# A change to a kernel

A Trainium2 kernel in raw Bass. Each change is traced through the code before it is run; then its result is given, and at the end why.

## The inputs

From the reference program:

~~~python
kernel_name = 'mk_flamingo_gated_d1_seqx_r2_c6c78f'
~~~

The reference program's inputs, by name, type and shape:

~~~text
x: float32 [8, 512, 512]
ctx_1024: float32 [8, 512, 512]
g_xattn: float32 [1]
g_ffn: float32 [1]
L0_xattn_Wq: float32 [512, 512]
L0_xattn_Wk: float32 [512, 512]
L0_xattn_Wv: float32 [512, 512]
L0_xattn_Wo: float32 [512, 512]
L0_xattn_bo: float32 [512]
L0_ffn_gate_w: float32 [512, 8]
L0_ffn_Wu: float32 [8, 512, 128]
L0_ffn_Wv: float32 [8, 512, 128]
L0_ffn_Wo: float32 [8, 128, 512]
~~~

## The kernel

This version passes the check below. Parts that the changes do not touch are left out, as marked.

~~~python
import concourse.bass as bass
from concourse import mybir
from contextlib import ExitStack
F32 = mybir.dt.float32
F16 = mybir.dt.float16
U32 = mybir.dt.uint32
ALU = mybir.AluOpType
ACT = mybir.ActivationFunctionType
AXX = mybir.AxisListType.X
P = 128
XS = 16.0
WS = 256.0
EPS = 1e-5
LN_CHAIN = 6
class Count:
    def __init__(self, value=0):
        self.value = value
    def take(self, n=1):
        now = self.value
        self.value = now + n
        return now
def since(eng, sem, count):
    if count > 0:
        eng.wait_ge(sem, count)
LN_CONSTANTS = (0.25, -0.5, XS)
def layernorm_factors(pool, link, stats, work, cst, rs, nb, n):
# ... lines 27 to 29 left out
    pool.tensor_tensor(d, col(1), col(4), ALU.subtract)
    pool.tensor_tensor(s, col(1), col(4), ALU.add)
    link(pool.tensor_tensor(m2, col(2), col(5), ALU.add))
    pool.tensor_tensor(a, d, d, ALU.mult)
    pool.tensor_scalar(m2, m2, 1.0 / n, EPS, ALU.mult, ALU.add)
    link(pool.tensor_scalar(s, s, -0.5, None, ALU.mult))
    link(pool.tensor_tensor(a, a, quarter, ALU.mult))
    link(pool.tensor_tensor(v, a, m2, ALU.add))
    link(pool.tensor_tensor(y, v, neg_half, ALU.pow))
    link(pool.tensor_tensor(rs, y, scale, ALU.mult))
    return pool.tensor_tensor(nb, s, rs, ALU.mult)
# ... lines 41 to 72 left out
def layer(nc, x, ctx_in, g1, wq, wk, wv, wo, bo, g2, gate_w, wu, wvf, wof, out, C):
    B, S, D = x.shape
    E, _, R = wu.shape
    HD = 64
    KC = D // P
    TT = S // P
    K = 2
# ... lines 80 to 86 left out
    UR = 2 * P
    ROWS = B * S
    REGION = UR + ROWS
    BE = ROWS // UR
    UNITS = ROWS * K // UR + E - 1
    HEAD = 8
    ROW = HEAD + 2 * D
    RING, XG = 6, 3
# ... lines 95 to 99 left out
    table = nc.dram_tensor("expert_rows", (E * REGION + P, ROW // 2), U32, kind="Internal").ap()
# ... lines 101 to 105 left out
    with ctx:
        sb = lambda name, shape, dt=F32: ctx.enter_context(nc.sbuf_tensor(name, shape, dt))
        ps = lambda name, shape, dt=F32: ctx.enter_context(nc.psum_tensor(name, shape, dt))
        sem = lambda name: ctx.enter_context(nc.semaphore(name))
# ... lines 110 to 127 left out
        Ph = sb("Ph", [P, 2, TT, S], F16)
# ... lines 129 to 131 left out
        second = sb("second_norm", [P, RING * ROW + 4 * D + 2 * D + 4 * D], F16)
        at = Count()
        take = lambda n: second[:, at.take(n):at.value]
        rows = take(RING * ROW).rearrange("p (s c) -> p s c", c=ROW)
        head = rows[:, :, 0:HEAD].bitcast(F32)
        row_part = lambda n, a: rows[:, n % RING, HEAD + a * D:HEAD + (a + 1) * D]
        row_words = rows.bitcast(U32)
        X2 = take(4 * D).bitcast(F32).rearrange("p (k d) -> p k d", k=2)
        xn2 = take(2 * D).bitcast(F32)
        x2T = take(4 * D).rearrange("p (k a c n) -> p k a c n", k=2, a=2, c=KC)
# ... lines 142 to 160 left out
        Wg = (sb("fg_hi", [P, KC, E], F16), sb("fg_lo", [P, KC, E], F16))
        lg = sb("lg", [P, TT, E])
        top = sb("top", [P, TT, 8])
        idx = sb("idx", [P, TT, 8], U32)
        idf = sb("idf", [P, TT, K])
        gap = sb("gap", [P, TT])
        gexp = sb("gexp", [P, TT])
        den = sb("den", [P, TT])
        w12 = sb("w12", [P, TT, K])
        chosen = sb("chosen", [P, TT, K, E])
        both = sb("both", [P, TT, E], F16)
        rk = sb("rank_counts", [P, TT + 1, E])
        rank = sb("rank", [P, TT, E])
        place = sb("place", [P, TT, K, E])
# ... lines 175 to 183 stand in the diff
        ids = sb("row_numbers", [P, 2, K], U32)
        wsel = sb("unit_weights", [P, 4, K])
        wu_s = sb("unit_scales", [P, 2, K])
# ... lines 187 to 194 stand in the diff
        ucmp = p32[:, E * BE:E * BE + UNITS * E].rearrange("p (u e) -> p u e", e=E)
        ucmp2 = p32[:, E * BE + UNITS * E:E * BE + 2 * UNITS * E].rearrange("p (u e) -> p u e", e=E)
        spare = p32[:, E * BE + 2 * UNITS * E:4 * S]
        th, s32 = spare[:, 0:UR], spare[:, UR:2 * UR]
        sT = [spare[:, (2 + a) * UR:(3 + a) * UR].bitcast(F16) for a in range(2)]
        xg = heads[:, 0:XG * K * ROW].rearrange("p (r k c) -> p r k c", r=XG, k=K)
        xg_words = xg.rearrange("p r k c -> p (r k) c").bitcast(U32).rearrange("p (r k) c -> p r k c", k=K)
        xg_head = xg[:, :, :, 0:HEAD].rearrange("p r k c -> p (r k) c").bitcast(F32)
        uT = heads[:, XG * K * ROW:XG * K * ROW + 8 * D].rearrange("p (r a n) -> p r a n", r=2, a=2)
        y_sb = heads[:, XG * K * ROW + 8 * D:XG * K * ROW + 16 * D].bitcast(F32) \
            .rearrange("p (r k d) -> p r k d", r=2, k=K)
        ST = ps("ST", [P, 2, S])
        MX = ps("MX", [P, 2, S])
        PV = ps("PV", [P, 2, 4, P])
        G = ps("G", [P, 2, S])
        U, Vp = MX[:, 0, 0:UR], MX[:, 1, 0:UR]
# ... lines 211 to 228 left out
        chain = sem("vector_chain")
# ... lines 230 to 255 left out
        gw_ld = sem("gate_w_loaded")
        gw_hi = sem("gate_w_hi_written")
        gw_ready = sem("gate_w_ready")
        tanh2_done = sem("f_gate_tanh_done")
        gap_ready = sem("logit_gap_ready")
        exp_ready = sem("gap_exp_ready")
        both_ready = sem("choices_ready")
        outsider_ready = sem("outsider_places_ready")
        outsider_st = sem("outsider_numbers_stored")
        pos_ready = sem("places_ready")
        scattered = [[sem(f"rows_scattered{r}{h}") for h in range(2)] for r in range(2)]
        fw_ld = [sem(f"f_weights_loaded{k}") for k in range(3)]
        fw_hi = sem("f_weight_hi_written")
        fw_lo = sem("f_weight_lo_written")
# ... lines 270 to 275 stand in the diff
        w_sel = sem("unit_scales_ready")
        ids_ready = sem("unit_row_numbers_ready")
        u_filled, v_filled = sem("u_filled"), sem("v_filled")
        tanh_ready, a_done, s_done = sem("tanh_ready"), sem("u_bank_free"), sem("v_bank_free")
        s_hi, s_lo = sem("sT_hi_written"), sem("sT_lo_written")
        y_filled, y_taken = sem("y_tiles_done"), sem("y_tiles_taken")
        added = [sem(f"results_added{r}") for r in range(2)]
        QK_DMAS = 12
        STEPS = B * 4
        PIECES = [(n, e) for n in "uvo" for e in range(0, E, 2)]
        def slot_and_use(g):
            return g % 4, g // 4 + 1
        def spans(w):
            slots = [(TT * w + t) % RING for t in range(TT)]
            cut = slots.index(0) if 0 in slots[1:] else 0
# ... lines 291 to 296 left out
        def _(sp):
# ... lines 298 to 317 left out
            def load_residual(n):
                k = n % 2
                since(sp, x2_st[k], n // 2 * 16)
                since(sp, xn2_ready, 2 * (n - 1))
# ... lines 322 to 333 left out
            def load_piece(i):
                n, e = PIECES[i]
                k = i % 3
                since(sp, fw_st[k], i // 3 * 16)
                if i == 2:
                    sp.wait_ge(w_ready, 3)
                dst = f_raw[k].rearrange("p (c r) -> p c r", r=R if n != "o" else D)
                src = {"u": wu, "v": wvf}[n].rearrange("e d r -> (e d) r")[e * D:(e + 2) * D] if n != "o" \
                    else wof.rearrange("e r d -> (e r) d")[e * R:(e + 2) * R]
                sp.dma_start(dst, src.rearrange("(c p) r -> p c r", p=P)).then_inc(fw_ld[k], 16)
            def store_piece(i):
                n, e = PIECES[i]
                sp.wait_ge(fw_lo, i + 1)
                sp.dma_start(fw_dram[n][:, :, e:e + 2, :].rearrange("p a e d -> p a (e d)"),
# ... lines 348 to 353 stand in the diff
                sp.dma_start(stage[n][:], w.rearrange("(c p) n -> p c n", p=P)).then_inc(w_ld[n], 16)
            sp.dma_start(tgbo[:], bo.rearrange("(a n) -> a n", a=1).to_broadcast([P, D])).then_inc(const_ld, 16)
            sp.dma_start(gate[:, 0:1], g1.rearrange("(a n) -> a n", a=1).to_broadcast([P, 1])).then_inc(const_ld, 16)
            sp.dma_start(gate2[:, 0:1], g2.rearrange("(a n) -> a n", a=1).to_broadcast([P, 1])).then_inc(const_ld, 16)
            sp.dma_start(g_stage[:], gate_w.rearrange("(c p) e -> p c e", p=P)).then_inc(gw_ld, 16)
            sp.wait_ge(w_ready, 1)
            sp.dma_start(stage["o"][:], wo.rearrange("(c p) n -> p c n", p=P)).then_inc(w_ld["o"], 16)
            sp.wait_ge(zero_ready, 1)
            zeros = Pl[:].rearrange("p h t s -> p (h t s)")[:, 0:K * ROW].bitcast(U32).unsqueeze(1).to_broadcast([P, E, K * ROW // 2])
            sp.dma_start(table[0:E * REGION].rearrange("(e r) c -> e r c", e=E)[:, 0:UR].rearrange("e (p k) c -> p e (k c)", k=K),
                         zeros).then_inc(prefix_st, 16)
            sp.wait_ge(init_done, 2)
            arrange(-2)
# ... lines 367 to 400 left out
                        sp.wait_ge(fw_st[1], len(PIECES) // 3 * 16)
                        sp.wait_ge(fw_st[2], len(PIECES) // 3 * 16)
                        load_split(n)
                if g == STEPS - 2:
                    sp.wait_ge(filled, use["k", STEPS - 3] + 1)
                    load_split("o")
            for b in range(B):
                for j in range(4):
                    step(b, j)
            for g in range(STEPS, STEPS + 5):
                if g < STEPS + 4:
                    load_residual(g - 4)
                turn(g - 5)
# ... lines 414 to 420 stand in the diff
                    sp.wait_ge(scattered[r][h], B // 2 * 2 * K * 16)
            def unit_rows(s):
                r = s % XG
                if s >= XG:
                    sp.wait_ge(m_filled, 2 * (s - XG) + 2)
                    sp.wait_ge(w_sel, s - XG + 1)
                    sp.wait_ge(ids_ready, s - XG + 1)
                first = sp.value_load(unit_off[0:1, s:s + 1], min_val=0, max_val=E * REGION - UR)
                sp.dma_start(xg_words[:, r], table[bass.ds(first, UR), :].rearrange("(p k) c -> p k c", k=K)) \
                    .then_inc(rows_ld[r], 16)
            for s in range(UNITS):
# ... lines 432 to 438 stand in the diff
            def link(ins):
                ins.then_inc(pool_chain, 1)
                pool.wait_ge(pool_chain, links.take() + 1)
            def hold():
                since(pool, held, holds.value)
                nc.gpsimd.tensor_tensor(junk[:], C["ones32"][:, 0:1], C["ones32"][:, 0:1], ALU.mult).then_inc(held, 1)
                holds.take()
            def factors(b):
                pool.wait_ge(stats_ready, (b + 1) * TT)
                layernorm_factors(nc.gpsimd, link, stats, work, C["ln"], rs[:], nb[:], D).then_inc(ln_ready, 1)
            def factors2(n):
                k = n % 2
                pool.wait_ge(x2_stat, n + 1)
                v, y, r_, b_ = (ln2[:, k, i:i + 1] for i in range(4))
                link(nc.gpsimd.tensor_scalar(v, mv[:, k, 1:2], EPS, None, ALU.add))
                link(nc.gpsimd.tensor_tensor(y, v, C["ln"][:, 1, 0:1], ALU.pow))
                link(nc.gpsimd.tensor_scalar(r_, y, XS, None, ALU.mult))
                nc.gpsimd.tensor_scalar(b_, mv[:, k, 0:1], r_, -1.0, ALU.mult, ALU.mult).then_inc(ln2_ready, 1)
            def add_bias(n):
                k = n % 2
                pool.wait_ge(x2_ld[k], (n // 2 + 1) * 16)
                nc.gpsimd.tensor_tensor(X2[:, k, :], X2[:, k, :], tgbo[:], ALU.add).then_inc(xb_ready, 1)
            def row_lo(n):
                pool.wait_ge(xn2_ready, 2 * n + 2)
                nc.gpsimd.tensor_tensor(row_part(n, 1), xn2, row_part(n, 0), ALU.subtract).then_inc(row_split, 1)
            def scatter(w, h):
                pool.wait_ge(pos_ready, w + 1)
                hold()
                for t in (2 * h, 2 * h + 1):
                    for k in range(K):
                        c = t * K + k
# ... lines 470 to 481 stand in the diff
            factors(0)
            nc.gpsimd.memset(V[:, :, :, :, HD:HD + 1], 1.0).then_inc(init_done, 1)
            nc.gpsimd.memset(Pl[:], 0.0).then_inc(zero_ready, 1)
            pool.wait_ge(xn_ready, TT)
            factors(1)
            pool.wait_ge(tanh_done, 1)
            nc.gpsimd.tensor_scalar(tgbo[:], tgbo[:], gate[:, 1:2], None, ALU.mult).then_inc(tgbo_ready, 1)
            pool.wait_ge(tgbo_ready, 1)
            pool.wait_ge(prefix_st, 16)
            def step(b, j):
                g = 4 * b + j
                if g >= 5:
                    factors2(g - 5)
                if b:
                    add_bias(g - 4)
                for hh in range(2):
                    hd = b * HB + 2 * j + hh
                    for c in (2, 3):
                        pool.wait_ge(ph_ready, hd * 4 + c + 1)
                        nc.gpsimd.tensor_tensor(Pl[:, hh, c, :], P32[:, c, :], Ph[:, hh, c, :],
                                                ALU.subtract).then_inc(pl_pool, 1)
                    if hh == 0:
                        if g >= 5:
# ... lines 505 to 512 stand in the diff
                for j in range(4):
                    step(b, j)
            for g in range(STEPS, STEPS + 7):
                if g < STEPS + 5:
                    factors2(g - 5)
                if g < STEPS + 4:
                    add_bias(g - 4)
                if g < STEPS + 5:
                    row_lo(g - 5)
                if g % 4 == 2:
                    scatter(g // 4 - 2, 0)
# ... lines 524 to 540 stand in the diff
                        .then_inc(added[s % 2], 16)
            for s in range(UNITS):
                unit(s)
        @block.scalar
        def _(act):
            def bank(name):
                return G[:, use[name] % 2, :]
            def hi_part(name, dst, scale):
                act.wait_ge(filled, use[name] + 1)
                src = bank(name)
                if dst.shape[-1] != S:
                    src = src.rearrange("p (c n) -> p c n", c=dst.shape[1])
                nc.scalar.activation(dst, src, ACT.Copy, scale=scale).then_inc(hi_done, 1)
            def normalise(n):
# ... lines 555 to 560 left out
            def exps(hd, hh, *which):
                for c in which:
                    act.wait_ge(st_filled, hd * 4 + c + 1)
                    since(act, pl_vec if c < 2 else pl_pool, hd * 2 + c % 2 - 1)
                    nc.scalar.activation(P32[:, c, :], ST[:, c % 2, :], ACT.Exp,
                                         scale=0.125 / SC2).then_inc(p_ready, 1)
                    since(act, pv_done, hd - 1)
# ... lines 568 to 587 left out
            def normalise2(n):
                k = n % 2
                act.wait_ge(ln2_ready, n + 1)
                since(act, row_split, n)
# ... lines 592 to 653 left out
                    side(ahead + 1)
            for b in range(B):
                for j in range(4):
                    step(b, j)
            for g in range(STEPS, STEPS + 6):
                if g < STEPS + 4:
                    hi_part(("oT", g - 4), oT[0][:], 1.0)
                if g < STEPS + 5:
                    normalise2(g - 5)
                if g % 4 == 1:
                    gap_exp(g // 4 - 2)
            def unit_hi(s):
                act.wait_ge(m_filled, 2 * s + 1)
                nc.scalar.activation(uT[:, s % 2, 0, :], turned_f[0], ACT.Copy).then_inc(t_hi, 1)
# ... lines 668 to 674 stand in the diff
                                         scale=wu_s[:, r, k:k + 1]).then_inc(y_taken, 1)
            unit_hi(0)
            for s in range(UNITS):
                act.wait_ge(u_filled, s + 1)
                nc.scalar.activation(th, U, ACT.Tanh, scale=0.5 / (XS * WS)).then_inc(tanh_ready, 1)
                if s < UNITS - 1:
                    unit_hi(s + 1)
                act.wait_ge(s_done, s + 1)
                since(act, y_filled, (s - 1) * K)
                nc.scalar.activation(sT[0][:, s % 2 * UR:(s % 2 + 1) * UR], s32, ACT.Copy).then_inc(s_hi, 1)
                if s:
                    results(s - 1)
            results(UNITS - 1)
        @block.vector
        def _(dve):
            links = Count(0)
            def link(ins):
                ins.then_inc(chain, 1)
                dve.wait_ge(chain, links.take() + 1)
            def bank(name):
                return G[:, use[name] % 2, :]
            def lo_part(name, dst, hi_view, scale):
# ... lines 697 to 700 left out
                nc.vector.scalar_tensor_tensor(out=dst, in0=src, scalar=scale, in1=hi_view,
                                               op0=ALU.mult, op1=ALU.subtract).then_inc(evacuated, 1)
# ... lines 703 to 706 left out
            def row_max(n, k, odd):
                dve.wait_ge(mx_filled, n + 1)
                nc.vector.tensor_reduce(out=mx[:, k // TT, k % TT:k % TT + 1], in_=MX[:, (k + odd) % 2, :], axis=AXX,
                                        op=ALU.max).then_inc(mx_taken, 1)
            def negate(n):
                dve.wait_ge(mx_taken, n)
                nc.vector.tensor_scalar(mneg[:], mx[:].rearrange("p h t -> p (h t)"), -1.0 / SC2, SHIFT,
                                        ALU.mult, ALU.add).then_inc(mneg_ready, 1)
# ... lines 715 to 722 left out
            def v_lo(n):
                r, t = n // TT % 2, n % TT
                dve.wait_ge(hi_done, hi_uses["v", n] + 1)
                nc.vector.scalar_tensor_tensor(
                    out=V[:, r, t, :, HD + 1:], in0=bank(("v", n)).rearrange("p (h d) -> p h d", d=HD), scalar=QS,
                    in1=V[:, r, t, :, 0:HD], op0=ALU.mult, op1=ALU.subtract).then_inc(evacuated, 1)
            def head_out(hd, r):
# ... lines 730 to 734 left out
                nc.vector.tensor_tensor(O[r][:, :, h * HD:(h + 1) * HD], PV[:, hh, :, 0:HD],
                                        rec[:, hh, :].unsqueeze(2).to_broadcast([P, TT, HD]),
                                        ALU.mult).then_inc(o_ready, 1)
            def probs_lo(hd, hh, c):
                dve.wait_ge(ph_ready, hd * 4 + c + 1)
                nc.vector.tensor_tensor(Pl[:, hh, c, :], P32[:, c, :], Ph[:, hh, c, :],
                                        ALU.subtract).then_inc(pl_vec, 1)
            def x2_rows(n):
# ... lines 743 to 745 left out
                nc.vector.scalar_tensor_tensor(out=X2[:, k, :], in0=bank(("out", n)), scalar=gate[:, 2:3],
                                               in1=X2[:, k, :], op0=ALU.mult, op1=ALU.add).then_inc(evacuated, 1)
                dve.wait_ge(evacuated, use["out", n] + 1)
                link(nc.vector.bn_stats(row_stats[:], X2[:, k, :]))
                since(dve, ln2_ready, n - 1)
                nc.vector.bn_aggr(mv[:, k, :], row_stats[:]).then_inc(x2_stat, 1)
            def weight_lo(n, k):
                dve.wait_ge(w_hi, k + 1)
                nc.vector.scalar_tensor_tensor(out=W[n][1][:].rearrange("p c n -> p (c n)"),
                                               in0=stage[n][:].rearrange("p c n -> p (c n)"), scalar=WS,
                                               in1=W[n][0][:].rearrange("p c n -> p (c n)"),
                                               op0=ALU.mult, op1=ALU.subtract).then_inc(w_ready, 1)
            def piece_lo(i):
                k = i % 3
                dve.wait_ge(fw_hi, i + 1)
                nc.vector.scalar_tensor_tensor(out=f_split[k][:, 1, :], in0=f_raw[k], scalar=WS,
                                               in1=f_split[k][:, 0, :], op0=ALU.mult, op1=ALU.subtract).then_inc(fw_lo, 1)
            def take_logits(n):
                dve.wait_ge(filled, use["logits", n] + 1)
                nc.vector.tensor_scalar(lg[:, n % TT, :], bank(("logits", n))[:, 0:E], 1.0 / (XS * WS), None,
                                        ALU.mult).then_inc(evacuated, 1)
            def best_two(w):
# ... lines 768 to 771 left out
                since(dve, exp_ready, w)
                nc.vector.tensor_tensor(gap[:], top[:, :, 1:2].rearrange("p t o -> p (t o)"),
                                        top[:, :, 0:1].rearrange("p t o -> p (t o)"), ALU.subtract).then_inc(gap_ready, 1)
# ... lines 775 to 778 left out
                link(nc.vector.tensor_tensor(chosen[:].rearrange("p t k e -> p (t k) e"),
                                             C["iota"][:].unsqueeze(1).to_broadcast([P, TK, E]),
                                             idf[:].rearrange("p t k -> p (t k)").unsqueeze(2).to_broadcast([P, TK, E]),
                                             ALU.is_equal))
                nc.vector.tensor_tensor(both[:], chosen[:, :, 0, :], chosen[:, :, 1, :], ALU.add).then_inc(both_ready, 1)
            def take_ranks(w):
                dve.wait_ge(filled, use["ranks", w] + 1)
                nc.vector.tensor_copy(rk[:].rearrange("p t e -> p (t e)"), bank(("ranks", w))[:, 0:(TT + 1) * E]) \
                    .then_inc(evacuated, 1)
            def places(w):
                dve.wait_ge(exp_ready, w + 1)
                link(nc.vector.tensor_scalar(den[:], gexp[:], 1.0, None, ALU.add))
# ... lines 791 to 793 left out
                nc.vector.tensor_tensor(other, gexp[:], first, ALU.mult)
                link(nc.vector.tensor_tensor(rank[:], rk[:, 0:TT, :], base[:].unsqueeze(1).to_broadcast([P, TT, E]),
                                             ALU.add))
                nc.vector.tensor_tensor(base[:], base[:], rk[:, TT, :], ALU.add)
                for k in range(K):
                    last = nc.vector.tensor_tensor(place[:, :, k, :], chosen[:, :, k, :], rank[:], ALU.mult)
                link(last)
                link(nc.vector.tensor_reduce(pos_f[:], place[:].rearrange("p t k e -> p (t k) e"), AXX, ALU.add))
                for s0, t0, n in spans(w):
                    nc.vector.tensor_scalar(head[:, s0:s0 + n, 1:1 + K], w12[:, t0:t0 + n, :], gate2[:, 2:3], None, ALU.mult)
                    nc.vector.tensor_copy(head[:, s0:s0 + n, 0:1].rearrange("p t o -> p (t o)"),
                                          C["tokid"][:, TT * w + t0:TT * w + t0 + n])
                    nc.vector.tensor_copy(head[:, s0:s0 + n, 3:4], idf[:, t0:t0 + n, 0:1])
                if w >= 2:
                    for h in range(2):
# ... lines 809 to 831 stand in the diff
                                             C["thr"][:].unsqueeze(1).to_broadcast([P, E, BE]), ALU.is_gt))
                link(nc.vector.tensor_reduce(cum[:, 0, :], cmp, AXX, ALU.add))
                for k, d in enumerate((1, 2, 4)):
                    nc.vector.tensor_copy(cum[:, k + 1, 0:d], cum[:, k, 0:d])
                    link(nc.vector.tensor_tensor(cum[:, k + 1, d:E], cum[:, k, d:E], cum[:, k, 0:E - d], ALU.add))
                link(nc.vector.tensor_tensor(ucmp, spread_e(cum[:, 3, :]), spread_u(C["unit_no"][:]), ALU.is_le))
                nc.vector.tensor_reduce(limit, ucmp, AXX, ALU.add)
                link(nc.vector.tensor_tensor(ucmp2, ucmp, spread_e(cum[:, 0, :]), ALU.mult))
# ... lines 840 to 860 stand in the diff
                turned_lo(n)
                weight_lo("qkvo"[n], n)
            dve.wait_ge(init_done, 3)
            for h, row in ((0, HD), (1, 0)):
                nc.vector.memset(K2[row:row + 1, :, h, :], SC2).then_inc(init_done, 1)
            dve.wait_ge(tanh_done, 1)
            nc.vector.tensor_scalar(gate[:, 2:3], gate[:, 1:2], 1.0 / (XS * WS), None, ALU.mult).then_inc(gate_ready, 1)
            dve.wait_ge(tanh2_done, 1)
            nc.vector.tensor_scalar(gate2[:, 2:3], gate2[:, 1:2], 1.0 / (XS * WS), None, ALU.mult).then_inc(gate_ready, 1)
            nc.vector.tensor_copy(base[:], C["start"][:]).then_inc(gate_ready, 1)
            nc.vector.memset(out_head[:], 0.0)
            dve.wait_ge(gate_ready, 3)
            dve.wait_ge(gw_hi, 1)
            nc.vector.scalar_tensor_tensor(out=Wg[1][:], in0=g_stage[:], scalar=WS, in1=Wg[0][:], op0=ALU.mult,
                                           op1=ALU.subtract).then_inc(gw_ready, 1)
# ... lines 876 to 952 left out
                if g < STEPS + 4:
                    lo_part(("oT", g - 4), oT[1][:], oT[0][:], 1.0)
                    x2_rows(g - 4)
                take_logits(g - 6)
                if g % 4 == 1:
                    best_two(g // 4 - 2)
                    take_ranks(g // 4 - 2)
                    places(g // 4 - 2)
            unit_table()
            def unit_lo(s):
                dve.wait_ge(m_filled, 2 * s + 2)
                nc.vector.tensor_copy(uT[:, s % 2, 1, :], turned_f[1]).then_inc(t_lo, 1)
            def unit_weights(s):
# ... lines 966 to 971 stand in the diff
                                                    op0=ALU.not_equal, op1=ALU.mult))
                link(nc.vector.tensor_tensor(wsel[:, 2, :], wsel[:, 0, :], wsel[:, 1, :], ALU.add))
                since(dve, y_taken, (s - 1) * K)
                nc.vector.tensor_tensor(wu_s[:, s % 2, :], wsel[:, 2, :], valid[:, s, :], ALU.mult).then_inc(w_sel, 1)
            unit_lo(0)
            unit_weights(0)
            for s in range(UNITS):
                dve.wait_ge(tanh_ready, s + 1)
                nc.vector.scalar_tensor_tensor(out=th, in0=th, scalar=1.0, in1=U,
                                               op0=ALU.add, op1=ALU.mult).then_inc(a_done, 1)
                if s < UNITS - 1:
                    unit_lo(s + 1)
                dve.wait_ge(a_done, s + 1)
                dve.wait_ge(v_filled, s + 1)
                nc.vector.scalar_tensor_tensor(out=s32, in0=th, scalar=XS * 0.5 / (XS * WS) ** 2,
                                               in1=Vp, op0=ALU.mult, op1=ALU.mult).then_inc(s_done, 1)
                dve.wait_ge(s_hi, s + 1)
                half = slice(s % 2 * UR, (s % 2 + 1) * UR)
                nc.vector.tensor_tensor(sT[1][:, half], s32, sT[0][:, half], ALU.subtract).then_inc(s_lo, 1)
                if s < UNITS - 1:
                    unit_weights(s + 1)
        @block.tensor
        def _(pe):
            def bank(name):
                u = use[name]
                since(pe, evacuated, u - 1)
# ... lines 998 to 1006 left out
            def transposes(name, src):
                g = bank(name)
                for c in range(KC):
                    last = nc.tensor.transpose(g[:, c * P:(c + 1) * P], src[:, c * P:(c + 1) * P], C["ident"][:])
# ... lines 1011 to 1025 left out
            def row_max_scores(g, k):
# ... lines 1027 to 1030 left out
                if k == 1:
                    since(pe, mrow_ready, g)
                else:
                    since(pe, mx_taken, g * (2 * TT) + k - (1 if k > 1 else 0))
                nc.tensor.matmul(MX[:, (k + g) % 2, :], Q1[:, s, h, t * P:(t + 1) * P], K1[:, s, h, :],
                                 start=True, stop=True).then_inc(mx_filled, 1)
            def max_transpose(g):
                pe.wait_ge(mneg_ready, g + 1)
                nc.tensor.transpose(MX[0:2 * TT, g % 2, 0:P], mneg[:], C["ident"][:]).then_inc(mx_filled, 1)
            def scores(b, j, k):
# ... lines 1041 to 1044 left out
                since(pe, ph_ready, n - 1)
# ... lines 1046 to 1049 left out
            def weighted(hd, t):
                r, h, hh = hd // HB % 2, hd % HB, hd % 2
                if t == 0:
                    pe.wait_ge(pl_vec, hd * 2 + 2)
                    pe.wait_ge(pl_pool, hd * 2 + 2)
                    since(pe, o_ready, hd - 1)
# ... lines 1056 to 1077 left out
            def ranks(w):
                g = bank(("ranks", w))
                pe.wait_ge(both_ready, w + 1)
                for t in range(TT + 1):
                    for k in range(min(t + 1, TT)):
                        last = nc.tensor.matmul(g[:, t * E:(t + 1) * E], C["tri"][:] if k == t else C["ones"][:],
                                                both[:, k, :], start=k == 0, stop=k == min(t, TT - 1))
# ... lines 1085 to 1168 left out
            def unit_transposes(s):
                r = s % XG
                pe.wait_ge(rows_ld[r], (s // XG + 1) * 16)
                for a, taken in ((0, t_hi), (1, t_lo)):
                    since(pe, taken, s)
                    for c in range(KC):
                        for k in range(K):
                            last = nc.tensor.transpose(turned_f[a][:, c * UR + k * P:c * UR + (k + 1) * P],
                                                       xg[:, r, k, HEAD + a * D + c * P:HEAD + a * D + (c + 1) * P], C["ident16"][:])
                    last.then_inc(m_filled, 1)
            def up(n, dst, e, s, done):
                parts = [(m, a, c) for c in range(KC) for m, a in PASSES]
                for k, (m, a, c) in enumerate(parts):
                    w = FW[n][m][:, bass.ds(e, 1), c * P:(c + 1) * P].rearrange("p o n -> p (o n)")
                    last = nc.tensor.matmul(dst, w, uT[:, s % 2, a, c * UR:(c + 1) * UR], start=k == 0,
                                            stop=k == len(parts) - 1)
                last.then_inc(done, 1)
            def down(s, e):
                pe.wait_ge(s_lo, s + 1)
                r = s % 2
                for t in range(K):
                    since(pe, y_taken, (s - 2) * K + t + 1)
                    for a, m in PASSES:
                        w = FW["o"][m][:, bass.ds(e, 1), :].rearrange("p o n -> p (o n)")
# ... lines 1193 to 1195 left out
            def expert_of(s):
                return pe.value_load(unit_expert[0:1, s:s + 1], min_val=0, max_val=E - 1)
# ... lines 1198 to 1203 left out
            for s in range(UNITS):
                pe.wait_ge(t_hi, s + 1)
                pe.wait_ge(t_lo, s + 1)
                since(pe, a_done, s)
                up("u", U, e, s, u_filled)
                if s < UNITS - 1:
                    unit_transposes(s + 1)
                since(pe, s_done, s)
# ... lines 1212 to 1215 left out
                if s < UNITS - 1:
                    e = expert_of(s + 1)
            down(UNITS - 1, e_before)
def program(nc, x, ctx_1024, g_xattn, g_ffn, wq, wk, wv, wo, bo, gate_w, wu, wvf, wof, out):
    B, S, D = x.shape
    E = wu.shape[0]
    TT, UR, ROWS = S // P, 2 * P, B * S
    UNITS = ROWS * 2 // UR + E - 1
    with ExitStack() as ctx:
        sb = lambda name, shape, dt=F32: ctx.enter_context(nc.sbuf_tensor(name, shape, dt))
        written = ctx.enter_context(nc.semaphore("constants_written"))
        C = {"ident": sb("identity", [P, P]), "ident16": sb("identity16", [P, P], F16),
             "tri": sb("tri", [P, P], F16), "ones": sb("ones", [P, P], F16),
             "ones32": sb("ones32", [P, 1]), "ln": sb("ln_constants", [P, len(LN_CONSTANTS), TT]),
# ... lines 1230 to 1236 stand in the diff
            def _(dve):
                for k, value in enumerate(LN_CONSTANTS):
                    nc.vector.memset(C["ln"][:, k, :], value)
                nc.vector.memset(C["ones"][:], 1.0)
                dve.wait_ge(written, 3)
                nc.vector.tensor_copy(C["ident16"][:], C["ident"][:])
                nc.vector.tensor_copy(C["tri"][:], above[:])
            @block.gpsimd
            def _(pool):
                iota = lambda z, step, first, per_row: nc.gpsimd.iota(
                    z[:], [[step, z.shape[1]]], base=first, channel_multiplier=per_row,
                    allow_small_or_imprecise_dtypes=True)
                nc.gpsimd.memset(wide[:], 1.0).then_inc(written, 1)
                pool.wait_ge(written, 1)
                nc.gpsimd.affine_select(out=C["ident"][:], in_=wide[:], compare_op=ALU.is_equal, fill=0.0, base=0,
                                        pattern=[[-1, P]], channel_multiplier=1).then_inc(written, 1)
                nc.gpsimd.affine_select(out=above[:], in_=wide[:], compare_op=ALU.is_gt, fill=0.0, base=0,
                                        pattern=[[1, P]], channel_multiplier=-1).then_inc(written, 1)
                iota(C["iota"], 1, 0, 0)
                iota(C["start"], ROWS + UR, UR, 0)
                iota(C["thr"], UR, 0, 0)
                iota(C["unit_no"], 1, 0, 0)
# ... lines 1259 to 1264 stand in the diff
_INS = ["x", "ctx_1024", "g_xattn", "g_ffn", "L0_xattn_Wq", "L0_xattn_Wk", "L0_xattn_Wv", "L0_xattn_Wo",
        "L0_xattn_bo", "L0_ffn_gate_w", "L0_ffn_Wu", "L0_ffn_Wv", "L0_ffn_Wo"]
def kernel(**inputs):
    import numpy as _np
    import concourse.bacc as _bacc
    from concourse import mybir as _mybir
    from concourse.bass_utils import run_bass_kernel_spmd as _run
    nc = _bacc.Bacc("TRN2", target_bir_lowering=False, num_devices=1)
    arrays, args = {}, []
    for name in _INS:
        a = _np.ascontiguousarray(inputs[name])
        arrays[f"in_{name}_dram"] = a
        args.append(nc.dram_tensor(f"in_{name}_dram", a.shape, _mybir.dt.from_np(a.dtype), kind="ExternalInput").ap())
    out = nc.dram_tensor("out_0_dram", (8, 512, 512), _mybir.dt.float32, kind="ExternalOutput").ap()
# ... lines 1279 to 1281 left out
~~~

## The check

Each version is built for the chip and then run in the instruction-level simulator with its race detector on. The run must end, and the outputs must be finite and agree with the reference within bounds. A version can fail by a data race, a semaphore race, a deadlock, NaN or inf, wrong values, a read of memory that it has not written, or a refusal by the build. The simulator fills memory that was never written with NaN and refuses most reads of bytes that still belong to an earlier tile.

## Change 1, to the kernel above

~~~diff
--- before.py
+++ after.py
@@ -175,9 +175,9 @@
         pos_f = sb("pos_f", [P, TK])
         pos_st = sb("pos_staged", [P, 2, TK], U32)
         base = sb("base", [P, E])
-        out_rank = sb("outsider_rank", [P, 2, TT, E])
-        out_pos = sb("outsider_places", [P, TT, E], U32)
-        out_head = sb("outsider_heads", [P, TT, 4])
+        out_rank = sb("outsider_rank", [P, 2, K, E])
+        out_pos = sb("outsider_places", [P, K, E], U32)
+        out_head = sb("outsider_heads", [P, K, 4])
         junk = sb("junk", [P, 1])
         nt = sb("nt", [P, 2, E])
         cum = sb("cum", [P, 4, E])
@@ -187,8 +187,8 @@
         spare_h = Ph[:].rearrange("p h t s -> p (h t s)").bitcast(F32)
         at = Count()
         take = lambda n: spare_h[:, at.take(n):at.value]
-        ue, unit_expert, unit_off = take(UNITS), take(UNITS).bitcast(U32), take(UNITS).bitcast(U32)
-        uw = take(5 * UNITS).rearrange("p (k u) -> p k u", k=5)
+        ue, unit_expert, unit_off, need = (take(UNITS) if k == 0 else take(UNITS).bitcast(U32) for k in range(4))
+        uw = take(7 * UNITS).rearrange("p (k u) -> p k u", k=7)
         valid = take(K * UNITS).rearrange("p (u k) -> p u k", k=K)
         p32 = P32[:].rearrange("p t s -> p (t s)")
         cmp = p32[:, 0:E * BE].rearrange("p (e b) -> p e b", e=E)
@@ -270,6 +270,7 @@
         fw_st = [sem(f"f_weights_stored{k}") for k in range(3)]
         fw_back = {n: sem(f"f{n}_split_loaded") for n in "uvo"}
         table_ready = sem("unit_table_ready")
+        need_ready = sem("needed_adds_ready")
         rows_ld = [sem(f"unit_rows_loaded{r}") for r in range(XG)]
         m_filled = sem("unit_rows_turned")
         t_hi, t_lo = sem("unit_hi_written"), sem("unit_lo_written")
@@ -348,6 +349,8 @@
                              f_split[i % 3]).then_inc(fw_st[i % 3], 16)
             def load_split(n):
                 sp.dma_start(fw_slab[n], fw_dram[n].rearrange("p a e d -> p (a e d)")).then_inc(fw_back[n], 16)
+            for r in range(2):
+                sp.sem_inc(added[r], 16)
             for t in range(TT):
                 load_tile(0, t)
             for n, w in (("q", wq), ("k", wk), ("v", wv)):
@@ -414,7 +417,7 @@
                 if g < STEPS + 4:
                     store_x2(g - 4)
             sp.wait_ge(table_ready, 2)
-            sp.wait_ge(outsider_st, E * TT * 16)
+            sp.wait_ge(outsider_st, E * K * 16)
             sp.wait_ge(prefix_st, 16)
             for r in range(2):
                 for h in range(2):
@@ -432,7 +435,7 @@
                 unit_rows(s)
             for r in range(2):
                 sp.wait_ge(x2_st[r], TILES // 2 * 16)
-                sp.wait_ge(added[r], (UNITS + 1 - r) // 2 * 2 * 16)
+                sp.wait_ge(added[r], 16 + (UNITS + 1 - r) // 2 * 2 * 16)
         @block.gpsimd
         def _(pool):
             links, holds = Count(0), Count(0)
@@ -470,12 +473,13 @@
                         nc.gpsimd.indirect_dma_start(table, bass.IndirectOffsetOnAxis(pos_st[:, w % 2, c:c + 1], 0),
                                                      row_words[:, (TT * w + t) % RING, :], None) \
                             .then_inc(scattered[w % 2][h], 16)
-            def name_outsiders(t):
-                if t == 0:
-                    pool.wait_ge(outsider_ready, 1)
+            def name_outsiders(e):
+                pool.wait_ge(outsider_ready, 1)
+                if e == 0:
                     hold()
-                for e in range(E):
-                    nc.gpsimd.indirect_dma_start(table.rearrange("r (q w) -> (r q) w", w=4), bass.IndirectOffsetOnAxis(out_pos[:, t, e:e + 1], 0),
+                for t in range(K):
+                    nc.gpsimd.indirect_dma_start(table.rearrange("r (q w) -> (r q) w", w=4),
+                                                 bass.IndirectOffsetOnAxis(out_pos[:, t, e:e + 1], 0),
                                                  out_head[:, t, :].bitcast(U32), None).then_inc(outsider_st, 16)
             nc.gpsimd.memset(K2, 0.0).then_inc(init_done, 1)
             nc.gpsimd.memset(Q2, 0.0).then_inc(init_done, 1)
@@ -505,8 +509,8 @@
                             row_lo(g - 5)
                         if g >= 10 and j >= 2:
                             scatter(b - 2, j - 2)
-                        if g in (12, 13, 16, 17):
-                            name_outsiders((12, 13, 16, 17).index(g))
+                        if 12 <= g < 28 and j < 2:
+                            name_outsiders((g - 12) // 4 * 2 + j)
                 if j == 3 and b < B - 2:
                     factors(b + 2)
             for b in range(B):
@@ -524,17 +528,15 @@
                     scatter(g // 4 - 2, 1)
             for r in range(2):
                 pool.wait_ge(x2_st[r], TILES // 2 * 16)
+            pool.wait_ge(need_ready, 1)
             def unit(s):
-                r = s % XG
-                pool.wait_ge(rows_ld[r], (s // XG + 1) * 16)
-                since(pool, added[s % 2], s // 2 * 2 * 16)
-                ins = nc.gpsimd.tensor_copy(ids[:, s % 2, :], xg_head[:, r * K:(r + 1) * K, 0:1].rearrange("p k o -> p (k o)"))
-                ins.then_inc(ids_ready, 1)
                 pool.wait_ge(ids_ready, s + 1)
+                if s:
+                    before = pool.value_load(need[0:1, s:s + 1], min_val=16, max_val=32 * UNITS)
+                    pool.wait_ge(added[(s - 1) % 2], before)
                 hold()
                 pool.wait_ge(y_taken, K * (s + 1))
-                if s:
-                    pool.wait_ge(added[(s - 1) % 2], ((s - 1) // 2 + 1) * 2 * 16)
+                pool.wait_ge(added[s % 2], 16 + s // 2 * 2 * 16)
                 for k in range(K):
                     nc.gpsimd.indirect_dma_start(out_rows, bass.IndirectOffsetOnAxis(ids[:, s % 2, k:k + 1], 0),
                                                  y_sb[:, s % 2, k, :], None, compute_op=ALU.add) \
@@ -668,7 +670,7 @@
             def results(s):
                 r = s % 2
                 act.wait_ge(w_sel, s + 1)
-                since(act, added[r], s // 2 * 2 * 16)
+                act.wait_ge(added[r], 16 + s // 2 * 2 * 16)
                 for k in range(K):
                     act.wait_ge(y_filled, s * K + k + 1)
                     nc.scalar.activation(y_sb[:, r, k, :], Y[r][k], ACT.Identity,
@@ -809,23 +811,22 @@
                         dve.wait_ge(scattered[w % 2][h], w // 2 * 2 * K * 16)
                 nc.vector.tensor_copy(pos_st[:, w % 2], pos_f[:]).then_inc(pos_ready, 1)
             def outsiders():
-                number = C["tokid"][:, 0:TT].unsqueeze(2).to_broadcast([P, TT, E])
+                number = C["tokid"][:, 0:K].unsqueeze(2).to_broadcast([P, K, E])
                 spare_place = C["spare_place"][:].rearrange("p (t e) -> p t e", e=E)
-                list_row = C["start"][:].unsqueeze(1).to_broadcast([P, TT, E])
+                list_row = C["start"][:].unsqueeze(1).to_broadcast([P, K, E])
                 before, good = out_rank[:, 0], out_rank[:, 1]
-                nc.vector.tensor_copy(out_head[:, :, 0:1].rearrange("p t o -> p (t o)"), C["tokid"][:, 0:TT])
-                link(nc.vector.tensor_tensor(before, number, rk[:, 0:TT, :], ALU.subtract))
-                link(nc.vector.tensor_scalar(good, before, float(UR), None, ALU.is_lt))
-                link(nc.vector.tensor_tensor(good, good, both[:], ALU.is_gt))
+                nc.vector.tensor_copy(out_head[:, :, 0:1].rearrange("p t o -> p (t o)"), C["tokid"][:, 0:K])
+                link(nc.vector.tensor_tensor(before, rk[:, 0:K, :], number, ALU.subtract))
+                nc.vector.tensor_scalar(good, both[:, 0:K, :], 1.0, None, ALU.is_lt)
                 link(nc.vector.tensor_tensor(before, before, list_row, ALU.add))
-                link(nc.vector.tensor_scalar(before, before, float(-UR), float(ROW // 8), ALU.add, ALU.mult))
+                link(nc.vector.tensor_scalar(before, before, -1.0, float(ROW // 8), ALU.add, ALU.mult))
                 link(nc.vector.tensor_tensor(before, before, spare_place, ALU.subtract))
                 link(nc.vector.tensor_tensor(before, before, good, ALU.mult))
                 nc.vector.tensor_tensor(out_pos[:], before, spare_place, ALU.add).then_inc(outsider_ready, 1)
             def unit_table():
                 spread_e = lambda z: z.unsqueeze(1).to_broadcast([P, UNITS, E])
                 spread_u = lambda z: z.unsqueeze(2).to_broadcast([P, UNITS, E])
-                before, block_, limit, off, over = (uw[:, k, :] for k in range(5))
+                before, block_, limit, off, over, blocks, flag = (uw[:, k, :] for k in range(7))
                 link(nc.vector.tensor_tensor(nt[:, 0, :], base[:], C["start"][:], ALU.subtract))
                 nc.vector.tensor_scalar(nt[:, 1, :], nt[:, 0, :], float(-UR), None, ALU.add)
                 link(nc.vector.tensor_tensor(cmp, nt[:, 0, :].unsqueeze(2).to_broadcast([P, E, BE]),
@@ -840,21 +841,35 @@
                 link(nc.vector.tensor_reduce(before, ucmp2, AXX, ALU.add))
                 nc.vector.tensor_scalar(ue, limit, float(E - 1), None, ALU.min)
                 link(nc.vector.tensor_tensor(block_, C["unit_no"][:], before, ALU.subtract))
-                link(nc.vector.tensor_tensor(over, limit, ue, ALU.subtract))
                 nc.vector.tensor_copy(unit_expert, ue).then_inc(table_ready, 1)
-                link(nc.vector.scalar_tensor_tensor(out=block_, in0=over, scalar=float(BE), in1=block_,
-                                                    op0=ALU.mult, op1=ALU.add))
+                nc.vector.tensor_tensor(over, limit, ue, ALU.subtract)
                 link(nc.vector.tensor_tensor(ucmp, spread_e(C["iota"][:]), spread_u(ue), ALU.is_equal))
-                nc.vector.tensor_scalar(block_, block_, float(UR), None, ALU.mult)
-                link(nc.vector.tensor_tensor(ucmp2, ucmp, spread_e(nt[:, 1, :]), ALU.mult))
-                link(nc.vector.tensor_reduce(limit, ucmp2, AXX, ALU.add))
+                nc.vector.tensor_scalar(flag, block_, 0.0, None, ALU.is_equal)
+                link(nc.vector.tensor_tensor(ucmp2, ucmp, spread_e(cum[:, 0, :]), ALU.mult))
+                link(nc.vector.tensor_reduce(blocks, ucmp2, AXX, ALU.add))
+                nc.vector.tensor_tensor(ucmp, ucmp, spread_e(nt[:, 1, :]), ALU.mult)
+                link(nc.vector.tensor_tensor(blocks, blocks, flag, ALU.mult))
+                nc.vector.tensor_reduce(limit, ucmp, AXX, ALU.add)
+                link(nc.vector.tensor_tensor(block_, block_, blocks, ALU.add))
+                link(nc.vector.tensor_scalar(block_, block_, -1.0, float(UR), ALU.add, ALU.mult))
                 link(nc.vector.tensor_tensor(limit, limit, block_, ALU.min))
                 link(nc.vector.scalar_tensor_tensor(out=off, in0=ue, scalar=float(REGION), in1=limit,
                                                     op0=ALU.mult, op1=ALU.add))
                 nc.vector.tensor_scalar(unit_off, off, float(UR), None, ALU.add).then_inc(table_ready, 1)
-                link(nc.vector.tensor_tensor(over, block_, limit, ALU.subtract))
-                link(nc.vector.tensor_tensor(valid, C["row_no"][:].unsqueeze(1).to_broadcast([P, UNITS, K]),
-                                             over.unsqueeze(2).to_broadcast([P, UNITS, K]), ALU.is_ge))
+                nc.vector.tensor_tensor(block_, block_, limit, ALU.subtract)
+                step_ = flag[:, 0:UNITS - 1]
+                link(nc.vector.tensor_tensor(step_, off[:, 1:UNITS], off[:, 0:UNITS - 1], ALU.subtract))
+                link(nc.vector.scalar_tensor_tensor(out=block_, in0=over, scalar=float(ROWS), in1=block_,
+                                                    op0=ALU.mult, op1=ALU.add))
+                nc.vector.tensor_tensor(valid, C["row_no"][:].unsqueeze(1).to_broadcast([P, UNITS, K]),
+                                        block_.unsqueeze(2).to_broadcast([P, UNITS, K]), ALU.is_ge)
+                link(nc.vector.tensor_tensor(before[:, 0:UNITS - 1], ue[:, 1:UNITS], ue[:, 0:UNITS - 1], ALU.not_equal))
+                nc.vector.tensor_scalar(blocks[:, 0:UNITS - 1], step_, float(-UR), None, ALU.is_gt)
+                link(nc.vector.scalar_tensor_tensor(out=step_, in0=step_, scalar=float(UR), in1=blocks[:, 0:UNITS - 1],
+                                                    op0=ALU.is_lt, op1=ALU.mult))
+                link(nc.vector.tensor_tensor(step_, step_, before[:, 0:UNITS - 1], ALU.max))
+                nc.vector.scalar_tensor_tensor(out=need[:, 1:UNITS], in0=step_, scalar=32.0, in1=C["need"][:, 0:UNITS - 1],
+                                               op0=ALU.mult, op1=ALU.add).then_inc(need_ready, 1)
             for n in range(TT):
                 statistics(n)
             for n in range(TT):
@@ -966,6 +981,8 @@
                 r = s % XG
                 column = lambda i: xg_head[:, r * K:(r + 1) * K, i:i + 1].rearrange("p k o -> p (k o)")
                 dve.wait_ge(rows_ld[r], (s // XG + 1) * 16)
+                since(dve, added[s % 2], 16 + s // 2 * 2 * 16 if s > 1 else 0)
+                nc.vector.tensor_copy(ids[:, s % 2, :], column(0)).then_inc(ids_ready, 1)
                 nc.vector.scalar_tensor_tensor(out=wsel[:, 0, :], in0=column(3), scalar=ue[:, s:s + 1], in1=column(1),
                                                op0=ALU.is_equal, op1=ALU.mult)
                 link(nc.vector.scalar_tensor_tensor(out=wsel[:, 1, :], in0=column(3), scalar=ue[:, s:s + 1], in1=column(2),
@@ -1230,7 +1247,8 @@
              "iota": sb("expert_numbers", [P, E]), "start": sb("list_starts", [P, E]),
              "thr": sb("block_starts", [P, ROWS // UR]), "unit_no": sb("unit_numbers", [P, UNITS]),
              "tokid": sb("token_numbers", [P, B * TT]), "row_no": sb("window_row_numbers", [P, 2]),
-             "spare_place": sb("spare_places", [P, TT * E])}
+             "spare_place": sb("spare_places", [P, 2 * E]),
+             "need": sb("adds_before", [P, UNITS + 1])}
         with nc.sbuf_tensor("wide_ones", [P, P], F32) as wide, nc.sbuf_tensor("above", [P, P], F32) as above, \
                 nc.Block() as block:
             @block.vector
@@ -1259,6 +1277,8 @@
                 iota(C["tokid"], P, 0, 1)
                 iota(C["row_no"], 1, 0, 2)
                 iota(C["spare_place"], P, E * (ROWS + UR) * ((2 * D + 8) // 8), 1)
+                nc.gpsimd.iota(C["need"][:].rearrange("p (a r) -> p a r", r=2), [[32, (UNITS + 1) // 2], [0, 2]], base=16,
+                               channel_multiplier=0, allow_small_or_imprecise_dtypes=True)
                 nc.gpsimd.memset(C["ones32"][:], 1.0)
                 pool.wait_ge(written, 3)
         layer(nc, x, ctx_1024, g_xattn, wq, wk, wv, wo, bo, g_ffn, gate_w, wu, wvf, wof, out, C)
~~~

### Trace

1. The hunks in order.
- `out_rank`, `out_pos` and `out_head` shrink from TT=4 to K=2 tiles.
- `need` joins the spare `Ph` space, and `uw` grows from 5 to 7 rows.
- New semaphore `need_ready`.
- SP adds 16 to each `added[r]` at the start.
- SP waits on `outsider_st` for E*K*16, and on `added` for 16 more.
- `name_outsiders` goes by expert instead of by tile.
- Pool calls it at `12 <= g < 28 and j < 2`.
- Pool `unit` loses the `ids` copy and takes its wait value from `need`.
- Scalar `results` waits for 16 more on `added`.
- `outsiders` and `unit_table` are rewritten.
- `unit_weights` now writes `ids`.
- `spare_place` shrinks, and `C["need"]` is new with an iota.

2. Sizes: B=8, S=512, D=512, E=8, K=2, so ROWS=4096, UR=256, BE=16, REGION=4352, UNITS=32+7=39. `spare_h` is [P, 2*4*512/2] = 2048 floats. Four takes of 39, one of 273 and one of 78 make 507. This fits, and the tiles that shrink sit elsewhere.

3. Outsiders: do the prefix rows that are read still hold names? Place is `rk - number + start - 1`, which is region row 255 - i for the i-th non-chooser among the first 256 tokens. With c choosers there, rows c..255 get names. The lowest window starts at region row min(nt, 256), and nt >= c, so every row read is named. Unwanted ones go to `spare_place`: 16 columns at step 128 give offsets 0..2047, distinct, inside P*129=16512 spare units. The values stay near 4.5 million, below 2^24. `good` is unlinked, but three linked instructions follow before its use. The call that runs `outsiders` lies in left-out lines; the printed lines do not settle its step.

4. Calls: g = 12, 13, 16, 17, 20, 21, 24, 25 give e = 0..7. Each issues two DMAs of 16, in total 8*2*16=256, which equals SP's wait. Each call waits for `outsider_ready`. The count closes.

5. `added`: can the initial increment be confused with a DMA's? SP's 16 comes first. The Pool DMAs of unit 0 are issued only after `added[0]` >= 16, so the threshold 16 is met by SP alone. Unit s=2 waits 48 = 16+32, unit 38 waits 16+19*32=624. The final SP wait for r=0 is 16+20*32=656, for r=1 16+19*32=624; 20 even and 19 odd units match.

6. `need`: `C["need"]` is 16,16,48,48,... over 40 columns. need[s] = 32*step + 16 + 32*((s-1)//2). For s=1 with step 1 it is 48: unit 0 landed. With step 0 it is 16. For s=38 with step 1, 32+16+18*32=624: unit 37 landed. The value is per unit and identical on all partitions; `pool.value_load(need[0:1, s:s + 1]...)` comes after `need_ready`. An unmet skip leaves only units s-1 and s in flight, since the other waits cover s-2 and earlier.

7. Does step 0 leave two adds on one row? The new order runs the truncated last block first, then blocks 0..nb-2. With nb=2 and nt=300 the offsets go 44 then 0: difference -44, so step is 1. With nb=3 the first difference is at most -256 and the windows are disjoint. The last block and block nb-2 may overlap, but they are then at least two units apart. Different experts give `not_equal` = 1. Surplus units keep ue=7; the repeated windows differ by 0 and give step 1. `over*ROWS` makes `valid` zero there. The arithmetic holds.

8. `ids` moved to Vector: is the slot reused early? `since(dve, added[s % 2], 16 + s // 2 * 2 * 16 if s > 1 else 0)` holds unit s until unit s-2's adds landed. Pool waits `ids_ready` >= s+1 and then runs `hold()` before its DMAs. A cycle? Vector's `unit_weights(s+1)` waits for the adds of s-1, which wait for Scalar's `results(s-1)`. That follows `s_hi` of s, which Vector passed already. It closes on the lines shown; part of the PE loop is left out.

9. `unit_table`, front part. Links are the Vector's only ordering between its own instructions in `unit_table`. `over` reads `limit` and `ue`, written before a linked instruction. `flag` is followed by two links before its use in `blocks*flag`. The in-place `ucmp * nt1` is followed by the linked `blocks` product, and then the reduction reads it. `limit` is followed by the linked `block_ + blocks`. `block_ - limit` is followed by the linked difference into `step_`, and then `block_` is read. Each unlinked write has a link between it and its reader.

10. `unit_table`, tail. After `link(... before ... ALU.not_equal)` comes
`nc.vector.tensor_scalar(blocks[:, 0:UNITS - 1], step_, float(-UR), None, ALU.is_gt)` with no link, and directly next
`link(nc.vector.scalar_tensor_tensor(out=step_, in0=step_, scalar=float(UR), in1=blocks[:, 0:UNITS - 1], ...`.
Does anything stand between the write of `blocks` and its read as `in1`? The previous link was waited before the write; the link of the reader is waited after the read. No instruction and no wait separates the two. Both name the same 38 columns, so the read overlaps the write entirely.

11. Could same-engine order cover it? The Trainium skill's VectorE page says that the drain does not make a same-engine read-after-write safe and that a semaphore removes the stale read; it measured a stale tail. Also `step_` is read by the first and overwritten by the second, an unfenced in-order pair of lesser weight. The read of `blocks` is unordered on every run, as the code is straight-line and runs once.

12. Remaining: the following `max` and the `need` write are each preceded by a link, and `valid` is two or more links ahead of its readers. The iota into a [20,2] pattern is ordinary Pool work on SBUF. Nothing else printed fails.

13. Weighing: the counts, the window order and the skipped waits all hold. The unlinked `blocks` write with its immediate reader is certain, and is met in `unit_table` before any unit's add. The forecast is that the race detector reports a data race on `blocks` between two Vector instructions.

Verdict before the run: it fails with a data race (chance of passing: 5 in 100).

### Result

The version failed with a data race.

~~~text
RaceCondition: Single-core race (core 0)
READ(Ph) without proper synchronization with prior op WRITE(Ph) which is DVE instruction #1210, but this READ is only synchronized with DVE instructions through #1209.
Prior Instruction I-8482 : DVE TensorScalarPtr wait:S[vector_chain]>=194 out=[dt.float32@Ph_set+351:[[2048, 128], [1, 38]]] in=[dt.float32@Ph_set+390:[[2048, 128], [1, 38]], -256] op0=AluOpType.is_gt reverse0=False op1=AluOpType.bypass reverse1=False apply_transpose=False is_tensor_scalar_addr=False is_scalar_tensor_tensor=False is_tensor_tensor_scan=False negate_second_output=False 
Current Instruction I-8483 : DVE TensorScalarPtr out=[dt.float32@Ph_set+390:[[2048, 128], [1, 38]]] in=[dt.float32@Ph_set+390:[[2048, 128], [1, 38]], 256, dt.float32@Ph_set+351:[[2048, 128], [1, 38]]] op0=AluOpType.is_lt reverse0=False op1=AluOpType.mult reverse1=False apply_transpose=False is_tensor_scalar_addr=False is_scalar_tensor_tensor=True is_tensor_tensor_scan=False negate_second_output=False  update:S[vector_chain]++1
~~~

## Trying a fix

Step 10 found it. The prior `is_gt` writes 38 floats of `blocks` at `Ph_set+351`; the current `is_lt` reads them, holding `step_` at 390. `vector_chain` >= 194 precedes the write, so the read is covered only through #1209. A link on #1210 supplies the wait.

~~~diff
--- before.py
+++ after.py
@@ -865,5 +865,5 @@
                                         block_.unsqueeze(2).to_broadcast([P, UNITS, K]), ALU.is_ge)
                 link(nc.vector.tensor_tensor(before[:, 0:UNITS - 1], ue[:, 1:UNITS], ue[:, 0:UNITS - 1], ALU.not_equal))
-                nc.vector.tensor_scalar(blocks[:, 0:UNITS - 1], step_, float(-UR), None, ALU.is_gt)
+                link(nc.vector.tensor_scalar(blocks[:, 0:UNITS - 1], step_, float(-UR), None, ALU.is_gt))
                 link(nc.vector.scalar_tensor_tensor(out=step_, in0=step_, scalar=float(UR), in1=blocks[:, 0:UNITS - 1],
                                                     op0=ALU.is_lt, op1=ALU.mult))
~~~

The link makes the write of `blocks` complete before `in1` is read, and also orders the read of `step_` before its overwrite. `links` counts the extra increment itself, so later chain waits stay matched. The other unlinked writes in `unit_table`, `outsiders` and `unit_weights` have a wait before their readers. The remaining risk is a hidden fault in the later adds, where `need` lets two units overlap; the printed counts and windows speak against it. Chance of passing: 84 in 100.

The patched version stopped with an error in the simulator.

~~~text
RuntimeError: Attempt to update semaphore #205 results_added0 in software dma but it must start at 0 and instead its value is 16
~~~

### A second try, on top of the first

The first fault is gone: the run no longer stops at `blocks`, and another fault of the change shows. `results_added0` is `added[0]`. Its value is 16 because SP runs `sp.sem_inc(added[r], 16)` at the start, before the first `indirect_dma_start` of `unit(0)`. A DMA that Pool issues is a software DMA and needs its semaphore at 0 on first use. Step 5 took that 16 as harmless. The repair drops it and takes 16 off every threshold: Pool, Scalar, Vector, SP's last wait and the iota's base. Then `need` is 32 times step plus 32 times (s-1)//2, which can be 0 at s = 1 and 2. Those two take the fixed 32, which waits for the unit before; from s = 3 the loaded value is at least 32.

~~~diff
--- before.py
+++ after.py
@@ -350,6 +350,4 @@
             def load_split(n):
                 sp.dma_start(fw_slab[n], fw_dram[n].rearrange("p a e d -> p (a e d)")).then_inc(fw_back[n], 16)
-            for r in range(2):
-                sp.sem_inc(added[r], 16)
             for t in range(TT):
                 load_tile(0, t)
@@ -436,5 +434,5 @@
             for r in range(2):
                 sp.wait_ge(x2_st[r], TILES // 2 * 16)
-                sp.wait_ge(added[r], 16 + (UNITS + 1 - r) // 2 * 2 * 16)
+                sp.wait_ge(added[r], (UNITS + 1 - r) // 2 * 2 * 16)
         @block.gpsimd
         def _(pool):
@@ -532,10 +530,12 @@
             def unit(s):
                 pool.wait_ge(ids_ready, s + 1)
-                if s:
-                    before = pool.value_load(need[0:1, s:s + 1], min_val=16, max_val=32 * UNITS)
+                if s > 2:
+                    before = pool.value_load(need[0:1, s:s + 1], min_val=32, max_val=32 * UNITS)
                     pool.wait_ge(added[(s - 1) % 2], before)
+                elif s:
+                    pool.wait_ge(added[(s - 1) % 2], 32)
                 hold()
                 pool.wait_ge(y_taken, K * (s + 1))
-                pool.wait_ge(added[s % 2], 16 + s // 2 * 2 * 16)
+                since(pool, added[s % 2], s // 2 * 2 * 16)
                 for k in range(K):
                     nc.gpsimd.indirect_dma_start(out_rows, bass.IndirectOffsetOnAxis(ids[:, s % 2, k:k + 1], 0),
@@ -671,5 +671,5 @@
                 r = s % 2
                 act.wait_ge(w_sel, s + 1)
-                act.wait_ge(added[r], 16 + s // 2 * 2 * 16)
+                since(act, added[r], s // 2 * 2 * 16)
                 for k in range(K):
                     act.wait_ge(y_filled, s * K + k + 1)
@@ -982,5 +982,5 @@
                 column = lambda i: xg_head[:, r * K:(r + 1) * K, i:i + 1].rearrange("p k o -> p (k o)")
                 dve.wait_ge(rows_ld[r], (s // XG + 1) * 16)
-                since(dve, added[s % 2], 16 + s // 2 * 2 * 16 if s > 1 else 0)
+                since(dve, added[s % 2], s // 2 * 2 * 16)
                 nc.vector.tensor_copy(ids[:, s % 2, :], column(0)).then_inc(ids_ready, 1)
                 nc.vector.scalar_tensor_tensor(out=wsel[:, 0, :], in0=column(3), scalar=ue[:, s:s + 1], in1=column(1),
@@ -1278,5 +1278,5 @@
                 iota(C["row_no"], 1, 0, 2)
                 iota(C["spare_place"], P, E * (ROWS + UR) * ((2 * D + 8) // 8), 1)
-                nc.gpsimd.iota(C["need"][:].rearrange("p (a r) -> p a r", r=2), [[32, (UNITS + 1) // 2], [0, 2]], base=16,
+                nc.gpsimd.iota(C["need"][:].rearrange("p (a r) -> p a r", r=2), [[32, (UNITS + 1) // 2], [0, 2]], base=0,
                                channel_multiplier=0, allow_small_or_imprecise_dtypes=True)
                 nc.gpsimd.memset(C["ones32"][:], 1.0)
~~~

Both semaphores now start at 0 and rise only by Pool's adds, to 640 and 608 after 20 and 19 units, as SP's last waits ask. The loaded value at s = 38 is at most 32 + 18*32 = 608, which unit 37 supplies. The new fixed waits are for adds already issued, so no cycle arises. What remains is a fault in the adds themselves, which the run had not yet reached: two units in flight, or the register wait. Chance of passing: 80 in 100.

The patched version passed the check.

The run confirms both repairs together; the patched version was not run on a chip. The link orders the write of `blocks` before its read, and the counts of `added` start at 0. The patch cures both faults. It gives up the chosen wait at units 1 and 2, where the fixed 32 always waits for the unit before. No run tested that branch alone, so its need is not proven. From unit 3 the change's skip stays.

## Why change 1 failed

The first rule is from the Trainium skill's VectorE page: the drain does not make a same-engine read-after-write safe. Before the change `unit_table` had no `blocks` row and no such pair, and each unlinked result there had a linked instruction before its reader. A chip could read stale `blocks`, here the earlier `blocks * flag` product, and derive a wrong `need` from it. That exact pair is not run on a chip.

The second rule is from the Trainium skill's DMA page and the second message: a semaphore that a software DMA, one that Pool issues, updates must be 0 at its first DMA use. Before the change nothing but Pool's adds raised `added[r]`, and `since` left out the waits for 0, so no 16 in advance was needed. The build let the 16 through, and only the run refused it. What a chip would do with it is not shown.

The trace in hindsight. The forecast of a data race was right. Step 10 decided it: "No instruction and no wait separates the two".

Step 5's counts are right as arithmetic, but it missed that `added[r]` may not hold 16 when the first DMA updates it. The run after the first try stopped there, so step 12's "Nothing else printed fails" is false, and the counts that step 13 weighs hold only as arithmetic. In the patched version the thresholds of steps 5 and 6 are 16 lower, except that units 1 and 2 always wait for 32 on the unit before.

Step 7 is false in "the repeated windows differ by 0". Surplus units restart at `block_` 0, so with `nt` = 700 their offsets are 444, 0, 256, 444, 444; the differences are -444, 256, 188, 0. Overlapping neighbours there still get step 1 (that `nt` was not run on its own).

Step 11's lesser pair on `step_` is fenced in the patched version by the same link.

Step 3 leaves the `outsiders` call, and step 8 part of the PE loop, to left-out lines.

To carry over. When a change rewrites a chain of small Vector instructions, check for each unlinked write whether a linked instruction or a wait stands between it and its first reader, even when the two are adjacent on the same engine. When a change gives a semaphore a head start, check also whether a software DMA, one that Pool issues, updates it, since it must then be 0 at its first DMA use.
